# A change to a kernel

A Trainium2 kernel in raw Bass. Each change is traced through the code before it is run; then its result is given, and at the end why.

## The inputs

From the reference program:

~~~python
kernel_name = 'mk_decoder_postln_d2_seqx_r4_3f0a8c'
~~~

The reference program's inputs, by name, type and shape:

~~~text
x: float32 [8, 256, 512]
ctx_1024: float32 [8, 256, 256]
fside_BxSx2_0: float32 [8, 256, 2]
mask_BxS2_bf1: bool [8, 256]
L0_attn_Wq: float32 [2048, 512]
L0_attn_Wkv: float32 [256, 512]
L0_attn_Wkvh: float32 [32, 512]
L0_attn_Wg: float32 [32, 512]
L0_attn_Wout: float32 [512, 2048]
L0_xattn_Wq: float32 [512, 512]
L0_xattn_Wkv: float32 [256, 1024]
L0_xattn_Wout: float32 [512, 512]
L0_xattn_bout: float32 [512]
L0_ffn_gate_w: float32 [8, 512]
L0_ffn_w_up: float32 [1408, 512]
L0_ffn_w_gate: float32 [1408, 512]
L0_ffn_w_down: float32 [512, 1408]
L0_ffn_up_A: float32 [8, 16, 512]
L0_ffn_up_B: float32 [8, 1408, 16]
L0_ffn_gate_A: float32 [8, 16, 512]
L0_ffn_gate_B: float32 [8, 1408, 16]
L0_ffn_down_A: float32 [8, 16, 1408]
L0_ffn_down_B: float32 [8, 512, 16]
L1_attn_Wq: float32 [512, 512]
L1_attn_Wk: float32 [512, 128]
L1_attn_Wv: float32 [512, 128]
L1_attn_Wo: float32 [512, 512]
L1_attn_bo: float32 [512]
L1_xattn_Wq: float32 [512, 2048]
L1_xattn_Wk: float32 [256, 1024]
L1_xattn_Wv: float32 [256, 1024]
L1_xattn_Wo: float32 [2048, 512]
L1_ffn_w1: float32 [2048, 512]
L1_ffn_g1: float32 [512]
L1_ffn_w2: float32 [2048, 512]
L1_ffn_g2: float32 [512]
L1_ffn_w3: float32 [512, 2048]
L1_ffn_g3: float32 [2048]
~~~

## The kernel

This version passes the check below. Parts that the changes do not touch are left out, as marked.

~~~python
from contextlib import ExitStack
import numpy as np
import concourse.bass as bass
from concourse import mybir
F32 = mybir.dt.float32
F16 = mybir.dt.float16
BF16 = mybir.dt.bfloat16
U8 = mybir.dt.uint8
U32 = mybir.dt.uint32
ALU = mybir.AluOpType
ACT = mybir.ActivationFunctionType
X_AXIS = mybir.AxisListType.X
P = 128
B = 8
N = 256
NT = N // P
E = 512
KE = E // P
# ... lines 19 to 30 left out
class Steps:
    def __init__(self, eng, counter, b):
        self.eng, self.counter, self.b, self.n = eng, counter, b, 0
    def done(self, ins):
        ins.then_inc(self.counter.handle, 1)
        self.n += 1
        self.eng.wait_ge(*self.counter.count(self.b, self.n))
    def check(self):
        assert self.n == self.counter.per_seq, (self.n, self.counter.per_seq)
class Scope:
# ... lines 41 to 51 left out
    def sb(self, name, shape, dt):
        return self.stack.enter_context(self.nc.sbuf_tensor(f"{self.tag}_{name}", shape, dt))
    def counter(self, name, per_seq):
        self.counters.append(Counter(self.sem(name), per_seq))
        return self.counters[-1]
    def sem(self, name):
        self.sems.append(self.stack.enter_context(self.nc.semaphore(f"{self.tag}_{name}")))
        return self.sems[-1]
# ... lines 60 to 65 left out
def three(pe, out, a_hi, a_lo, b_hi, b_lo, first, last):
    pe.matmul(out, a_hi, b_hi, start=first, stop=False, skip_group_check=True)
    pe.matmul(out, a_hi, b_lo, start=False, stop=False, skip_group_check=True)
    return pe.matmul(out, a_lo, b_hi, start=False, stop=last, skip_group_check=True)
def load_and_split(nc, sc, G, pieces):
    flat = []
    for src, hi, lo in pieces:
# ... lines 73 to 76 left out
        for k0 in range(0, k, step):
            for c0 in range(0, n, width):
                at = (slice(None), slice(k0, min(k, k0 + step)), slice(c0, c0 + width))
                flat.append((src[at], hi[at], lo[at], p, at[1].stop - k0, width))
    NSTAGE = min(G.NSTAGE, len(flat))
    landed = [sc.sem(f"w_landed{i}") for i in range(NSTAGE)]
    hi_done, lo_done = sc.sem("w_hi"), sc.sem("w_lo")
    with nc.sbuf_tensor(f"{sc.tag}_stage", [P, NSTAGE, G.STAGE], F32) as stage, nc.Block() as block:
# ... lines 85 to 87 left out
        def _(sp):
            for i, (src, hi, lo, p, k, n) in enumerate(flat):
                if i >= NSTAGE:
                    sp.wait_ge(lo_done, i - NSTAGE + 1)
                sp.dma_start(staged(i, p, k, n), src).then_inc(landed[i % NSTAGE], 16)
        @block.scalar
        def _(act):
            for i, (src, hi, lo, p, k, n) in enumerate(flat):
                act.wait_ge(landed[i % NSTAGE], 16 * (i // NSTAGE + 1))
                act.copy(hi, staged(i, p, k, n)).then_inc(hi_done, 1)
        @block.vector
        def _(dve):
            for i, (src, hi, lo, p, k, n) in enumerate(flat):
                dve.wait_ge(hi_done, i + 1)
                dve.tensor_tensor(lo, staged(i, p, k, n), hi, ALU.subtract).then_inc(lo_done, 1)
# ... lines 103 to 123 left out
def x_low(dve, b, s, xT, banks):
    for n in range(NT):
        dve.wait_ge(*s.x_hi.count(b, n + 1))
        at = slice(n * P, (n + 1) * P)
        dve.tensor_tensor(xT[1][:, :, at], banks[n][:, :].rearrange("p (k t) -> p k t", k=KE), xT[0][:, :, at],
                          ALU.subtract).then_inc(s.x_lo.handle, 1)
# ... lines 130 to 149 left out
def normalize(dve, s, b, n, G):
    x_tile = G.x[:, bass.ds(b * NT + n, 1), :]
    dve.wait_ge(*s.rstd_ready.count(b, n + 1))
    dve.tensor_scalar(x_tile, G.r[:, n:n + 1, :], G.mv[:, n, 0:1], G.rstd[:, n:n + 1],
                      ALU.subtract, ALU.mult).then_inc(s.x_done.handle, 1)
# ... lines 155 to 163 left out
def attn0(nc, G, W):
    H, D = 16, 128
    QC = 4
    HC = H // QC
    NS = 2
    NPB = 3
    with Scope(nc, "a0") as sc:
# ... lines 171 to 199 left out
        prob = sc.sb("prob", [P, NPB, NT, N], F32)
# ... lines 201 to 203 left out
        pT = [sc.sb(f"pT{i}", [P, 2, NT, N], F16) for i in range(2)]
# ... lines 205 to 236 left out
        consts = sc.sem("consts")
        SB, Y = G.psS, G.psP
        sc.start_counters()
        with nc.Block() as block:
# ... lines 241 to 279 left out
            def _(pe):
# ... lines 281 to 286 left out
                for b in range(B):
# ... lines 288 to 331 left out
                    def scores(h):
                        if h >= NS:
                            pe.wait_ge(*s.e_ready.count(b, h - NS + 1))
                        S = SB[h % NS]
# ... lines 336 to 382 left out
            def _(act):
                x_high(act, 0, s, xT, G.psS)
                for b in range(B):
                    for n in range(NT):
                        act.wait_ge(*s.pr_ready.count(b, n + 1))
                        act.copy(v[0][:, n, :], G.psS[n][:, D:2 * D]).then_inc(s.v_hi.handle, 1)
# ... lines 389 to 408 left out
                    def expo(h):
                        act.wait_ge(*s.m_ready.count(b, h + 1))
                        if h >= NPB:
                            act.wait_ge(*s.t_ready.count(b, G_P + h - NPB + 1))
                        S, r = SB[h % NS], h % NPB
                        act.activation(prob[:, r, 0, 0:P], S[:, 0:P], ACT.Exp, bias=negmax[:, r, 0:1],
                                       accum_out=sums[:, r, 0:1])
                        act.activation(prob[:, r, 1, :], S[:, N:2 * N], ACT.Exp, bias=negmax[:, r, 1:2],
                                       accum_out=sums[:, r, 1:2]).then_inc(s.e_ready.handle, 1)
# ... lines 418 to 426 left out
                    def hi_o(h):
                        act.wait_ge(*s.o_ready.count(b, h + 1))
                        act.copy(oT[0][:, h, :], G.psO[h % 2][:, 0:N]).then_inc(s.o_hi.handle, 1)
# ... lines 430 to 438 left out
            def _(dve):
# ... lines 440 to 442 left out
                for b in range(B):
                    steps = Steps(dve, s.chain, b)
                    def lo(g, out_lo, out_hi, src):
                        dve.wait_ge(*s.t_hi.count(b, g + 1))
                        dve.tensor_tensor(out_lo, src, out_hi, ALU.subtract).then_inc(s.t_lo.handle, 1)
# ... lines 448 to 470 left out
                    def lo_q(j):
                        n, c = divmod(j, QC)
                        at = (slice(None), slice(c * HC, (c + 1) * HC), slice(n * P, (n + 1) * P))
# ... lines 474 to 498 left out
                    for j in range(8):
                        n, c = divmod(j, QC)
                        at = (slice(None), slice(c * HC, (c + 1) * HC), slice(n * P, (n + 1) * P))
                        lo(G_K + j, kT[1][at], kT[0][at], G.psT[j % 2][:, :].rearrange("p (k t) -> p k t", k=HC))
                    def rowmax(h):
                        S, r = SB[h % NS], h % NPB
                        dve.wait_ge(*s.s_ready.count(b, h + 1))
                        if h >= NPB:
                            dve.wait_ge(*s.e_ready.count(b, h - NPB + 1))
                        dve.tensor_reduce(negmax[:, r, 0:1], S[:, 0:P], X_AXIS, ALU.max, negate=True)
                        dve.tensor_reduce(negmax[:, r, 1:2], S[:, N:2 * N], X_AXIS, ALU.max, negate=True)\
                            .then_inc(s.m_ready.handle, 1)
# ... lines 511 to 539 left out
                    for n in range(NT):
                        normalize(dve, s, b, n, G)
                    steps.check()
# ... lines 543 to 554 stand in the diff
        @block.vector
        def _(dve):
            count = 0
            dve.wait_ge(landed, 16)
            for j in range(4):
                out = ang[:, 0, :, :].rearrange("p t (a j) -> p t a j", a=2)[:, :, :, j]
                last = dve.tensor_scalar(out, pos[:, :, :], float(np.float32(10000.0) ** np.float32(-j / 4)), None,
                                         ALU.mult)
            def then(ins):
                nonlocal count
                count += 1
                ins.then_inc(step, 1)
# ... lines 567 to 586 left out
        def _(act):
            act.wait_ge(step, 7)
            act.activation(trig[:, :, :, :], ang[:, :, :, :], ACT.Sin).then_inc(sin_done, 1)
def small_attention(nc, G, W, tag, H, D, KVH, causal, from_ctx, wq_dram, wkv_dram, wo_dram, bias_dram, at):
    GD = 4 * D
    HB = P // GD
    QB, KB = H // HB, KVH // HB
    KW = KVH * D
    VW = D + 1
# ... lines 596 to 602 stand in the diff
    SCALE = float(1.0 / np.sqrt(D))
    KSRC = KC if from_ctx else KE
    KH = H if HB > 1 else KVH
    with Scope(nc, tag) as sc:
        wq = [sc.sb(f"wq{i}", [P, KE, E], F16) for i in range(2)]
        wkv = [sc.sb(f"wkv{i}", [P, KSRC, 2 * KW], F16) for i in range(2)]
# ... lines 609 to 618 left out
        if from_ctx:
            xattn0_tables(nc, sc, G, W, rope)
        xT = [sc.sb(f"xT{i}", [P, KE, N], F16) for i in range(2)]
        oT = [sc.sb(f"oT{i}", [P, KE, N], F16) for i in range(2)]
        qS = sc.sb("qS", [P, 2, QB, N], F16)
# ... lines 624 to 632 stand in the diff
        SB, ST, OB, PB = G.psS, G.psT, G.psO, G.psP
        s = Names()
        s.bank_ready, s.bank_act, s.bank_dve = sc.sem("bank_ready"), sc.sem("bank_act"), sc.sem("bank_dve")
        s.hi_done, s.v_done = sc.sem("hi_done"), sc.sem("v_done")
        s.s_ready, s.m_done, s.slot_done = sc.sem("s_ready"), sc.sem("m_done"), sc.sem("slot_done")
# ... lines 638 to 646 stand in the diff
                   (("k", 0, KB), ("k", 1, KB), ("q", 0, QB), ("q", 1, QB)) for b0 in range(0, nb, 8)]
        assert len(sk_uses) == len(at["sk"])
        FIRST, LAST = -H, (B + 1) * H + 5
        def pieces_at(t):
            i, slot = divmod(t, H)
            out = []
            for kind, n in (("x", 0), ("x", 1), *kv_kinds, ("q", 0), ("q", 1)):
                if at[f"{kind}{n}"] == slot and 0 <= i + 1 < B:
                    out.append((kind, i + 1, n))
            for j, place in enumerate(at["sk"]):
                if place == slot and 0 <= i + 1 < B:
                    out.append(("sk", i + 1, j))
            for g in range(NG):
                b, rest = divmod(t - at["peak"] - g * GH, H)
                if rest == 0 and 0 <= b + 1 < B:
                    out.append(("peak", b + 1, g))
            for kind in ("o", "y"):
                for n in range(NT):
                    if at[f"{kind}{n}"] == slot and 0 <= i - 1 < B:
                        out.append((kind, i - 1, n))
            return out
# ... lines 668 to 674 stand in the diff
            for kind, b, n in pieces_at(t):
                who = frees_bank(kind, n)
# ... lines 677 to 683 stand in the diff
        def is_free(kind, b, n):
            return freed[use[kind, b, n]]
        def peak_head(t):
            b, h = divmod(t - at["S"], H)
            return (b + 1, h) if 0 <= b + 1 < B else None
# ... lines 689 to 694 stand in the diff
            return max(use["sk", b, j] for j, u in enumerate(sk_uses) if u[0] == kind)
        with nc.Block() as block:
            @block.sync
# ... lines 698 to 700 left out
                sp.wait_ge(s.landed, 16)
            @block.gpsimd
            def _(pool):
# ... lines 704 to 727 stand in the diff
                                pool.wait_ge(s.x_done, NT * (b - 1) + n + 1)
                            pool.tensor_tensor(G.r[:, n, :], G.x[:, b * NT + n, :], bias[:, :], ALU.add)\
                                .then_inc(s.r_biased, 1)
                    for kind, b, n in pieces_at(t - 3):
# ... lines 732 to 736 left out
            def _(pe):
                def project(b, kind, n):
# ... lines 739 to 741 left out
                    if kind in ("q", "kv"):
                        pe.wait_ge(*is_free("x", b, n))
# ... lines 744 to 754 left out
                                            G.x[:, b * NT + n, k * P:(k + 1) * P], G.ident[:, :])
                    last.then_inc(s.bank_ready, 1)
                def turn_stack(b, j):
# ... lines 758 to 763 stand in the diff
                    flat = st.rearrange("p h a d -> p (h a d)")
                    bank = bank_of("sk", b, j)[:, :].bitcast(F16)
                    for i in range(nb):
                        last = pe.transpose(bank[:, i * P:(i + 1) * P], flat[:, (b0 + i) * P:(b0 + i + 1) * P],
                                            G.ident_h[:, :])
                    last.then_inc(s.bank_ready, 1)
                def turn_peaks(b, g):
                    pe.wait_ge(s.slot_done, NG * b + g + 1)
                    bank = bank_of("peak", b, g)[:, :].bitcast(F16)
# ... lines 773 to 784 left out
                def output(b, n):
                    pe.wait_ge(*is_free("o", b, n))
# ... lines 787 to 793 left out
                def scores(b, h):
                    a = b * H + h
                    if h == 0:
                        for j in range(len(sk_uses)):
                            pe.wait_ge(*is_free("sk", b, j))
                    if a >= 2:
                        pe.wait_ge(s.m_done, a - 1)
                    S, first = SB[a % 2], 0
                    for n in range(NT):
                        w = (n + 1) * P if causal else N
                        last = pe.matmul(S[:, first:first + w], qS[:, b % 2, h // HB, n * P:(n + 1) * P],
                                         kS[:, b % 2, k_of(h), 0:w], start=True, stop=not causal,
                                         skip_group_check=True)
# ... lines 807 to 811 left out
                def scores_turned(b, h):
                    c = b * H + h
                    if h % GH == 0:
                        pe.wait_ge(*is_free("peak", b, h // GH))
                    if c >= 2:
                        pe.wait_ge(s.e_done, c - 1)
                    S = ST[c % 2]
                    for m in range(NT):
                        q0 = m * P if causal else 0
                        out = S[:, m * N:m * N + N - q0]
                        last = pe.matmul(out, kS[:, b % 2, k_of(h), m * P:(m + 1) * P], qS[:, b % 2, h // HB, q0:N],
                                         start=True, stop=not causal, skip_group_check=True)
                        if causal:
                            last = pe.matmul(S[:, m * N:m * N + P], G.causal[:, :], G.ident_b[:, :],
                                             start=False, stop=True, skip_group_check=True)
                    last.then_inc(s.st_ready, 1)
# ... lines 828 to 838 stand in the diff
                        out = OB[j % 2][:, (n * GH + h % GH) * VW:(n * GH + h % GH + 1) * VW]
# ... lines 840 to 849 stand in the diff
                    if 0 <= t < B * H:
                        scores_turned(*divmod(t, H))
                    if (found := pv_head(t)) is not None:
                        pv(*found)
                    for kind, b, n in pieces_at(t):
# ... lines 855 to 868 left out
            def move_stack(copy, b, j):
                kind, n, b0, nb = sk_uses[j]
                src = bank_of("sk", b, j)[:, :].bitcast(F16)[:, 0:nb * P].rearrange("p (k t) -> p k t", k=nb)
# ... lines 872 to 876 left out
                out = kS[:, b % 2, HB * b0:HB * (b0 + nb), rows].rearrange("p (j e) n -> p j e n", e=HB)
                copy(out[0:GD, :, 0, :], src[0:GD])
                return copy(out[GD:P, :, 1, :], src[GD:P])
            @block.scalar
            def _(act):
                def expo(b, h):
# ... lines 883 to 889 stand in the diff
                        act.wait_ge(s.bank_ready, use["peak", b - 2, NG - 1] + 1)
                def k_stack_is_free(b):
                    if b:
                        act.wait_ge(s.bank_ready, last_sk(b - 1, "k") + 1)
                def stack_hi(b, kind, n, src, scale):
                    heads = H if kind == "q" else KVH
                    out = q_stack[:, b % 2, n, :, 0:3:2, :] if kind == "q" else k_stack[:, n, :, 0:2, :]
                    view = src.rearrange("p (h d) -> p h d", d=D)
# ... lines 898 to 910 stand in the diff
                        if kind in ("x", "o", "v", "kv", "peak") or turned_stack or (kind == "q" and not from_ctx):
                            bank = bank_of(kind, b, n)
                            act.wait_ge(s.bank_ready, use[kind, b, n] + 1)
                        if kind in ("x", "o"):
                            if kind == "x" and b:
                                act.wait_ge(s.bank_ready, use["q" if from_ctx else "kv", b - 1, NT - 1] + 1)
                                act.wait_ge(s.bank_ready, use["q", b - 1, NT - 1] + 1)
                            if kind == "o" and b:
                                act.wait_ge(s.bank_ready, use["y", b - 1, NT - 1] + 1)
                            hi = xT[0] if kind == "x" else oT[0]
# ... lines 921 to 927 stand in the diff
                            value(b, n, bank[:, KW:2 * KW]).then_inc(s.v_done, 1)
                        elif kind == "q" and not from_ctx:
                            q_stack_is_free(b)
                            stack_hi(b, "q", n, bank[:, :], SCALE).then_inc(s.hi_done, 1)
                        elif turned_stack:
                            if b >= 2:
                                act.wait_ge(s.st_ready, H * (b - 1))
                            move_stack(act.copy, b, n).then_inc(s.bank_act, 1)
                        elif kind == "peak":
# ... lines 937 to 943 stand in the diff
                            stack_hi(b, kind, n, part[:, unit(b, kind, n) % 2, 0, :], 1.0).then_inc(s.rot_hi, 1)
            @block.vector
            def _(dve):
                chained = [0]
                def step(ins):
                    chained[0] += 1
                    ins.then_inc(s.chain, 1)
                    dve.wait_ge(s.chain, chained[0])
                def rowmax(b, h):
                    a = b * H + h
                    dve.wait_ge(s.s_ready, a + 1)
                    S = SB[a % 2][:, 0:EW].rearrange("p (r m) -> p r m", r=PIECES)
                    dve.tensor_reduce(peak[:, h, :], S, X_AXIS, ALU.max).then_inc(s.m_done, 1)
                def fill_slots(b, g):
                    heads = slice(g * GH, (g + 1) * GH)
                    dve.wait_ge(s.m_done, b * H + (g + 1) * GH)
                    if causal:
                        step(dve.tensor_tensor(peak[:, heads, 1], peak[:, heads, 1], peak[:, heads, 2], ALU.max))
                    dve.tensor_scalar(q_stack[:, b % 2, :, heads, 3, 0], peak[:, heads, 0:NT].rearrange("p h n -> p n h"),
                                      -1.0 / SHIFT, None, ALU.mult).then_inc(s.slot_done, 1)
                def rotate_parts(b, kind, n):
# ... lines 965 to 967 left out
                    if u >= 2:
                        dve.wait_ge(s.stack_ready, u - 1)
# ... lines 970 to 974 left out
                    out = part[:, u % 2, 1, :].rearrange("p (h j e) -> p h j e", j=D // 2, e=2)
                    sin = tab[:, 1, :, :].rearrange("p a (j e) -> p a j e", e=2)
                    dve.tensor_tensor(out[:, :, :, 0], pairs[:, :, :, 1],
                                      sin[:, :, :, 0].broadcast_to([P, H, D // 2]), ALU.mult)
                    dve.tensor_tensor(out[:, :, :, 1], pairs[:, :, :, 0],
# ... lines 980 to 985 stand in the diff
                    rows = slice(n * P, (n + 1) * P)
                    if kind in ("x", "o"):
                        hi, lo = xT if kind == "x" else oT
                        ins = dve.tensor_tensor(lo[:, :, rows], bank[:, :].rearrange("p (k t) -> p k t", k=KE),
                                                hi[:, :, rows], ALU.subtract)
                    elif kind == "q":
                        st = q_stack[:, b % 2, n, :, :, :]
# ... lines 993 to 1000 stand in the diff
                def rows_of(b, g):
                    j = NG * b + g
                    dve.wait_ge(s.pv_done, b * H + (g + 1) * GH)
                    O = OB[j % 2][:, 0:NT * GH * VW].rearrange("p (n h d) -> p n h d", n=NT, h=GH)
                    if j:
                        dve.wait_ge(s.rows_done, j)
                    dve.reciprocal(inv[:, :, :], O[:, :, :, D]).then_inc(s.inv_ready, 1)
                    dve.wait_ge(s.inv_ready, j + 1)
                    if g == 0 and b:
                        dve.wait_ge(s.bank_ready, use["o", b - 1, NT - 1] + 1)
                    dve.tensor_tensor(o_rows[:, :, g * GH * D:(g + 1) * GH * D].rearrange("p n (h d) -> p n h d", d=D),
                                      O[:, :, :, 0:D], inv[:, :, :].rearrange("p n (h a) -> p n h a", a=1)
                                      .broadcast_to([P, NT, GH, D]), ALU.mult).then_inc(s.rows_done, 1)
                def measure(b, n):
# ... lines 1015 to 1018 left out
                    dve.wait_ge(*is_free("y", b, n))
# ... lines 1020 to 1023 left out
                def normalize(b, n):
                    dve.wait_ge(s.rstd_ready, NT * b + n + 1)
                    dve.tensor_scalar(G.x[:, b * NT + n, :], G.r[:, n, :], G.mv[:, n, 0:1], G.rstd[:, n:n + 1],
                                      ALU.subtract, ALU.mult).then_inc(s.x_done, 1)
                if HB > 1:
# ... lines 1029 to 1043 stand in the diff
                        elif kind == "sk" and n % 2 == 0:
                            dve.wait_ge(s.bank_ready, use[kind, b, n] + 1)
                            if b >= 2:
                                dve.wait_ge(s.st_ready, H * (b - 1))
# ... lines 1048 to 1053 stand in the diff
                        if kind == "y":
                            normalize(b, n)
# ... lines 1056 to 1068 stand in the diff
    NE, R = 8, 16
    NU = 4
    with Scope(nc, "f0") as sc:
        def pair(name, shape):
            return [sc.sb(f"{name}{i}", shape, F16) for i in range(2)]
# ... lines 1074 to 1145 left out
        consts = sc.sem("consts")
        sc.start_counters()
        with nc.Block() as block:
# ... lines 1149 to 1178 left out
            def _(pe):
                turn_x(pe, 0, s, G, xcur, G.psS)
                for b in range(B):
# ... lines 1182 to 1194 left out
                    for n in range(NT):
                        at = slice(n * P, (n + 1) * P)
# ... lines 1197 to 1226 left out
                    for i in range(TH_ + 3):
# ... lines 1228 to 1234 left out
                        if i == 1:
                            pe.wait_ge(*s.wts_ready.count(b, 1))
                            pe.matmul(G.psO[1][:, 0:NE], G.ident_h[:, :], G.ident_h[:, 0:NE], start=True, stop=True)
                            for j in range(2):
                                for part in range(2):
                                    last = pe.matmul(G.psO[1][:, j * N:(j + 1) * N], row_pick[:, j, :],
                                                     wts[part][:, :], start=part == 0, stop=part == 1,
                                                     skip_group_check=True)
# ... lines 1243 to 1252 left out
                        if i >= 3:
# ... lines 1254 to 1261 left out
                            for n in range(NT):
                                at = slice(n * P, (n + 1) * P)
# ... lines 1264 to 1267 left out
                    for n in range(NT):
                        at = slice(n * P, (n + 1) * P)
# ... lines 1270 to 1272 left out
            def _(act):
                x_high(act, 0, s, xT, G.psS)
                for b in range(B):
# ... lines 1276 to 1281 left out
                    for i in range(TH_ + 2):
# ... lines 1283 to 1297 left out
                        if i >= 2:
# ... lines 1299 to 1301 left out
                            act.copy(chs[0][:, t % 2, :, :], ch[:, t % 2, :, :]).then_inc(s.ch_hi.handle, 1)
                    x_high(act, b + 1, s, xT, G.psS)
            @block.vector
            def _(dve):
                dve.wait_ge(consts, 32)
                x_low(dve, 0, s, xT, G.psS)
                for b in range(B):
# ... lines 1309 to 1343 left out
                    for i in range(TH_ + 2):
# ... lines 1345 to 1354 left out
                        if i >= 2:
                            t = i - 2
                            dve.wait_ge(*s.ch_hi.count(b, t + 1))
                            dve.tensor_tensor(chs[1][:, t % 2, :, :], ch[:, t % 2, :, :], chs[0][:, t % 2, :, :],
                                              ALU.subtract).then_inc(s.ch_lo.handle, 1)
# ... lines 1360 to 1372 left out
def xattn1(nc, G, W):
    H, KVH, D = 16, 8, 128
    NS, NPB = 2, 3
    SCALE = float(1.0 / np.sqrt(np.float32(D)))
    with Scope(nc, "c1") as sc:
# ... lines 1378 to 1392 left out
        prob = sc.sb("prob", [P, NPB, NT, N], F32)
# ... lines 1394 to 1396 left out
        pT = pair("pT", [P, 2, NT, N])
# ... lines 1398 to 1403 left out
        NQ, NK, NV = H // 2, KVH // 2, NT * 2
# ... lines 1405 to 1425 left out
        landed, masks_ready = sc.sem("landed"), sc.sem("masks_ready")
        SB, Y = G.psS, G.psP
        PR = [G.psO[0], G.psO[1], G.psP[0], G.psP[1]]
        sc.start_counters()
        with nc.Block() as block:
# ... lines 1431 to 1453 left out
            def _(pe):
# ... lines 1455 to 1461 left out
                for b in range(B):
                    ctx_at = bass.ds(b * N, N)
                    for i in range(NPR):
# ... lines 1465 to 1475 left out
                        elif i < NK + NV:
                            n, cc = divmod(i - NK, 2)
                            at = bass.ds(b * N + n * P, P)
# ... lines 1479 to 1492 left out
                    def scores(h):
                        if h >= NS:
                            pe.wait_ge(*s.e_ready.count(b, h - NS + 1))
                        S, hk = SB[h % NS], h // 2
# ... lines 1497 to 1501 left out
                        pe.matmul(S[:, :].rearrange("p (n m) -> p n m", n=NT), ones_b[:, :], hidden, start=False,
                                  stop=True, skip_group_check=True).then_inc(s.s_ready.handle, 1)
# ... lines 1504 to 1539 left out
            def _(act):
                act.wait_ge(masks_ready, 4)
                x_high(act, 0, s, xT, G.psS)
                for b in range(B):
# ... lines 1544 to 1557 left out
                    def expo(h):
                        act.wait_ge(*s.m_ready.count(b, h + 1))
                        if h >= NPB:
                            act.wait_ge(*s.t_ready.count(b, h - NPB + 1))
                        S, r = SB[h % NS], h % NPB
                        for n in range(NT):
                            last = act.activation(prob[:, r, n, :], S[:, n * N:(n + 1) * N], ACT.Exp,
                                                  bias=negmax[:, r, n:n + 1], accum_out=sums[:, r, n:n + 1])
                        last.then_inc(s.e_ready.handle, 1)
# ... lines 1567 to 1572 left out
                    def hi_o(h):
                        act.wait_ge(*s.o_ready.count(b, h + 1))
                        act.copy(oT[0][:, h, :], G.psO[h % 2][:, 0:N]).then_inc(s.o_hi.handle, 1)
# ... lines 1576 to 1584 left out
            def _(dve):
# ... lines 1586 to 1595 left out
                for b in range(B):
                    steps = Steps(dve, s.chain, b)
                    dve.wait_ge(*s.seen_ready.count(b, 1))
                    for i in range(NPR):
# ... lines 1600 to 1602 left out
                        if i < NK:
                            at = (slice(None), slice(2 * i, 2 * i + 2), slice(None))
# ... lines 1605 to 1610 left out
                        else:
                            j = i - NK - NV
                            at = (slice(None), slice(2 * j, 2 * j + 2), slice(None))
                            last = dve.scalar_tensor_tensor(qT[1][at], two, SCALE, qT[0][at], ALU.mult, ALU.subtract)
                        last.then_inc(s.pr_lo.handle, 1)
                    def rowmax(h):
                        dve.wait_ge(*s.s_ready.count(b, h + 1))
                        if h >= NPB:
                            dve.wait_ge(*s.e_ready.count(b, h - NPB + 1))
                        dve.tensor_reduce(negmax[:, h % NPB, :], SB[h % NS][:, :].rearrange("p (n m) -> p n m", n=NT),
                                          X_AXIS, ALU.max, negate=True).then_inc(s.m_ready.handle, 1)
# ... lines 1622 to 1626 left out
                    def lo_p(h):
                        dve.wait_ge(*s.t_hi.count(b, h + 1))
                        dve.tensor_tensor(pT[1][:, h % 2, :, :], G.psT[h % 2][:, :].rearrange("p (m n) -> p m n", m=NT),
                                          pT[0][:, h % 2, :, :], ALU.subtract).then_inc(s.t_lo.handle, 1)
# ... lines 1631 to 1649 left out
def ternary_weights(nc, sc, G, drams, out, c127):
    WORDS = 8192
    with ExitStack() as stack:
        raw = stack.enter_context(nc.sbuf_tensor("f1_raw", [P, 3, WORDS], F32))
        def small(name, shape):
            return stack.enter_context(nc.sbuf_tensor(f"f1_{name}", shape, F32))
        part = small("part", [P, 3, 16])
# ... lines 1657 to 1660 left out
        sem = {k: sc.sem(k) for k in ("raw0", "raw1", "raw2", "w_step", "total_done", "logs_done", "signs_done", "abs_done")}
# ... lines 1662 to 1708 left out
def ffn1(nc, G, W):
# ... lines 1710 to 1713 left out
    with Scope(nc, "f1") as sc:
# ... lines 1715 to 1772 left out
        with nc.Block() as block:
# ... lines 1774 to 1788 left out
            def _(pool):
# ... lines 1790 to 1796 left out
                for b in range(B):
                    for j in range(NJ):
                        n, c = divmod(j, NCH)
                        pool.wait_ge(*s.h_ready.count(b, j + 1))
                        at = slice(c * E, (c + 1) * E)
# ... lines 1802 to 2006 left out
def build(nc, W, out, layers=6):
    with ExitStack() as stack:
        G = Names()
        G.STAGE, G.NSTAGE = 1024, 14
        def sb(name, shape, dt):
            return stack.enter_context(nc.sbuf_tensor(name, shape, dt))
# ... lines 2013 to 2026 left out
        bank = lambda name: stack.enter_context(nc.psum_tensor(name, [P, 512], F32))
# ... lines 2028 to 2069 left out
        ang = np.arange(N, dtype=np.float32)[:, None] * inv.astype(np.float32)[None, :]
# ... lines 2071 to 2083 left out
    for name, value in host.items():
        value = np.ascontiguousarray(value)
# ... lines 2086 to 2092 left out
~~~

## The check

Each version is built for the chip and then run in the instruction-level simulator with its race detector on. The run must end, and the outputs must be finite and agree with the reference within bounds. A version can fail by a data race, a semaphore race, a deadlock, NaN or inf, wrong values, a read of memory that it has not written, or a refusal by the build. The simulator fills memory that was never written with NaN and refuses most reads of bytes that still belong to an earlier tile.

## Change 1, to the kernel above

~~~diff
--- before.py
+++ after.py
@@ -543,12 +543,10 @@
 def xattn0_tables(nc, sc, G, W, rope):
     TWO_PI_HI, TWO_PI_LO = 6.28125, 2 * np.pi - 6.28125
     ROUND = float(1.5 * 2 ** 23)
-    pos = sc.sb("pos", [P, B * NT, 2], F32)
-    ang = sc.sb("ang", [P, 2, B * NT, 8], F32)
-    turns = sc.sb("turns", [P, 2, B * NT, 8], F32)
-    trig = sc.sb("trig", [P, 2, B * NT, 8], F32)
     landed, step, sin_done = sc.sem("pos_landed"), sc.sem("tab_step"), sc.sem("sin_done")
-    with nc.Block() as block:
+    with (nc.sbuf_tensor("c0_pos", [P, B * NT, 2], F32) as pos, nc.sbuf_tensor("c0_ang", [P, 2, B * NT, 8], F32) as ang,
+          nc.sbuf_tensor("c0_turns", [P, 2, B * NT, 8], F32) as turns,
+          nc.sbuf_tensor("c0_trig", [P, 2, B * NT, 8], F32) as trig, nc.Block() as block):
         @block.sync
         def _(sp):
             sp.dma_start(pos[:, :, :], W["fside"].rearrange("b (n p) a -> p (b n) a", p=P)).then_inc(landed, 16)
@@ -596,7 +594,8 @@
     NG = 4
     GH = H // NG
     GB = GH // HB
-    NPX = 5
+    NPX, NPH = 3, 6
+    NV = 2 if from_ctx else 3
     PIECES = 3 if causal else 2
     EW = 3 * P if causal else 2 * N
     SHIFT = 1024.0
@@ -624,9 +623,10 @@
         kS = sc.sb("kS", [P, 2, KH, N], F16)
         q_stack = sc.sb("q_stack", [P, 2, NT, H, 4, D], F16)
         k_stack = sc.sb("k_stack", [P, NT, KVH, 4, D], F16)
-        v_ones = sc.sb("v_ones", [P, 2, NT, KVH, VW], F32)
+        v_ones = [sc.sb(f"v_ones{i}", [P, NV, NT, KVH, VW], F16) for i in range(2)]
         part = sc.sb("part", [P, 2, 2, E], F32) if from_ctx else None
         prob = sc.sb("prob", [P, NPX, EW], F32)
+        pT = [sc.sb(f"pT{i}", [P, NPH, EW], F16) for i in range(2)]
         peak = sc.sb("peak", [P, H, PIECES], F32)
         inv = sc.sb("inv", [P, NT, GH], F32)
         o_rows = sc.sb("o_rows", [P, NT, E], F32)
@@ -638,9 +638,10 @@
         s.st_ready, s.e_done, s.pv_done, s.rows_done = (
             sc.sem("st_ready"), sc.sem("e_done"), sc.sem("pv_done"), sc.sem("rows_done"))
         s.rot_parts, s.rot_ready, s.rot_hi = sc.sem("rot_parts"), sc.sem("rot_ready"), sc.sem("rot_hi")
-        s.stack_ready, s.inv_ready = sc.sem("stack_ready"), sc.sem("inv_ready")
+        s.slot_clear, s.stack_ready, s.inv_ready = sc.sem("slot_clear"), sc.sem("stack_ready"), sc.sem("inv_ready")
         s.r_biased, s.chain, s.var_ready, s.rstd_ready, s.x_done = (
             sc.sem("r_biased"), sc.sem("chain"), sc.sem("var_ready"), sc.sem("rstd_ready"), sc.sem("x_done"))
+        s.p_hi_dve, s.p_hi_act, s.p_lo = sc.sem("p_hi_dve"), sc.sem("p_hi_act"), sc.sem("p_lo")
         s.zeroed, s.landed = sc.sem("zeroed"), sc.sem("bias_landed")
         kv_kinds = (("k", 0), ("k", 1), ("v", 0), ("v", 1)) if from_ctx else (("kv", 0), ("kv", 1))
         sk_uses = [(kind, n, b0, min(8, nb)) for kind, n, nb in
@@ -668,7 +669,7 @@
         def frees_bank(kind, n):
             if kind == "sk":
                 return "act" if n % 2 else "dve"
-            return "act" if kind in ("v", "peak") else "dve"
+            return "act" if kind == "peak" else "dve"
         use, freed, hi_at, v_at = {}, [], {}, {}
         freed_by = {"act": 0, "dve": 0}
         for t in range(FIRST, LAST):
@@ -677,7 +678,7 @@
                 freed_by[who] += 1
                 use[kind, b, n] = len(freed)
                 freed.append((s.bank_act if who == "act" else s.bank_dve, freed_by[who]))
-                if kind in ("x", "o", "kv") or (kind == "q" and not from_ctx):
+                if kind in ("x", "o", "v", "kv") or (kind == "q" and not from_ctx):
                     hi_at[kind, b, n] = len(hi_at) + 1
         def bank_of(kind, b, n):
             return PB[use[kind, b, n] % 2]
@@ -689,6 +690,13 @@
         def pv_head(t):
             b, h = divmod(t - at["PV"], H)
             return (b, h) if 0 <= b < B else None
+        def p_high(c):
+            return (s.p_hi_act if c % 2 else s.p_hi_dve), c // 2 + 1
+        def round_p(eng, copy, c):
+            eng.wait_ge(s.e_done, c + 1)
+            if c >= NPH:
+                eng.wait_ge(s.pv_done, c - NPH + 1)
+            copy(pT[0][:, c % NPH, :], prob[:, c % NPX, :]).then_inc(p_high(c)[0], 1)
         def unit(b, kind, n):
             return 4 * b + (0 if kind == "k" else 2) + n
         def last_sk(b, kind):
@@ -704,24 +712,37 @@
                 pool.memset(q_stack[:, :, :, :, 3, :], 0.0).then_inc(s.zeroed, 1)
                 pool.memset(k_stack[:, :, :, 3, 1:D], 0.0).then_inc(s.zeroed, 1)
                 pool.memset(k_stack[:, :, :, 3, 0:1], SHIFT).then_inc(s.zeroed, 1)
-                pool.memset(v_ones[:, :, :, :, D:VW], 1.0).then_inc(s.zeroed, 1)
-                def rotate(b, kind, n):
+                pool.memset(v_ones[0][:, :, :, :, D:VW], 1.0).then_inc(s.zeroed, 1)
+                pool.memset(v_ones[1][:, :, :, :, D:VW], 0.0).then_inc(s.zeroed, 1)
+                def add_parts(b, kind, n):
                     u = unit(b, kind, n)
                     pool.wait_ge(s.rot_parts, u + 1)
                     c, sn = part[:, u % 2, 0, :], part[:, u % 2, 1, :]
                     pool.tensor_tensor(c, c, sn, ALU.add).then_inc(s.rot_ready, 1)
+                def stack_lo(b, kind, n):
+                    u = unit(b, kind, n)
                     pool.wait_ge(s.rot_hi, u + 1)
                     out, hi = (q_stack[:, b % 2, n, :, 1, :], q_stack[:, b % 2, n, :, 0, :]) if kind == "q" else \
                         (k_stack[:, n, :, 2, :], k_stack[:, n, :, 0, :])
-                    pool.tensor_tensor(out, c.rearrange("p (h d) -> p h d", d=D), hi, ALU.subtract)
                     if kind == "q":
-                        pool.memset(q_stack[:, b % 2, n, :, 3, 0:1], 0.0)
-                    pool.drain().then_inc(s.stack_ready, 1)
+                        pool.memset(q_stack[:, b % 2, n, :, 3, 0:1], 0.0).then_inc(s.slot_clear, 1)
+                    pool.tensor_tensor(out, part[:, u % 2, 0, :].rearrange("p (h d) -> p h d", d=D), hi, ALU.subtract)\
+                        .then_inc(s.stack_ready, 1)
+                def low_p(c):
+                    pool.wait_ge(*p_high(c))
+                    pool.tensor_tensor(pT[1][:, c % NPH, :], prob[:, c % NPX, :], pT[0][:, c % NPH, :], ALU.subtract)\
+                        .then_inc(s.p_lo, 1)
                 pool.wait_ge(s.landed, 16)
                 for t in range(FIRST, LAST):
-                    for kind, b, n in pieces_at(t - 2):
-                        if from_ctx and kind in ("q", "k"):
-                            rotate(b, kind, n)
+                    if 0 <= t - 2 < B * H:
+                        low_p(t - 2)
+                    if from_ctx:
+                        for kind, b, n in pieces_at(t - 2):
+                            if kind in ("q", "k"):
+                                add_parts(b, kind, n)
+                        for kind, b, n in pieces_at(t - 4):
+                            if kind in ("q", "k"):
+                                stack_lo(b, kind, n)
                     for kind, b, n in pieces_at(t - 1):
                         if kind == "o":
                             if b:
@@ -758,6 +779,8 @@
                     kind, n, b0, nb = sk_uses[j]
                     if from_ctx:
                         pe.wait_ge(s.stack_ready, unit(b, kind, n) + 1)
+                        if kind == "q":
+                            pe.wait_ge(s.slot_clear, NT * b + n + 1)
                     else:
                         pe.wait_ge(*is_free("q" if kind == "q" else "kv", b, n))
                     st = q_stack[:, b % 2, n, :, :, :] if kind == "q" else k_stack[:, n, :, :, :]
@@ -828,11 +851,9 @@
                 def pv(b, h):
                     g, c = h // GH, b * H + h
                     j = NG * b + g
-                    pe.wait_ge(s.e_done, c + 1)
-                    if h == 0 and from_ctx:
-                        pe.wait_ge(*is_free("v", b, NT - 1))
-                    elif h == 0:
-                        pe.wait_ge(s.v_done, NT * (b + 1))
+                    pe.wait_ge(s.p_lo, c + 1)
+                    if h == 0:
+                        pe.wait_ge(*is_free("v" if from_ctx else "kv", b, NT - 1))
                     if h % GH == 0 and j >= 2:
                         pe.wait_ge(s.rows_done, j - 1)
                     for n in range(NT):
@@ -840,10 +861,12 @@
                         ms = range(n + 1 if causal else NT)
                         for m in ms:
                             q0 = m * N + n * P - (m * P if causal else 0)
-                            last = pe.matmul(out, prob[:, c % NPX, q0:q0 + P], v_ones[:, b % 2, m, h * KVH // H, :],
-                                             start=m == 0, stop=m == ms[-1], skip_group_check=True)
+                            hk = h * KVH // H
+                            last = three(pe, out, pT[0][:, c % NPH, q0:q0 + P], pT[1][:, c % NPH, q0:q0 + P],
+                                         v_ones[0][:, b % NV, m, hk, :], v_ones[1][:, b % NV, m, hk, :],
+                                         m == 0, m == ms[-1])
                     last.then_inc(s.pv_done, 1)
-                pe.wait_ge(s.zeroed, 6 if HB > 1 else 4)
+                pe.wait_ge(s.zeroed, 7 if HB > 1 else 5)
                 for t in range(FIRST, LAST):
                     if (found := peak_head(t)) is not None:
                         scores(*found)
@@ -883,7 +906,7 @@
                     c = b * H + h
                     act.wait_ge(s.st_ready, c + 1)
                     if c >= NPX:
-                        act.wait_ge(s.pv_done, c - NPX + 1)
+                        act.wait_ge(s.p_lo, c - NPX + 1)
                     act.activation(prob[:, c % NPX, :], ST[c % 2][:, 0:EW], ACT.Exp).then_inc(s.e_done, 1)
                 def q_stack_is_free(b):
                     if b >= 2:
@@ -898,13 +921,11 @@
                     act.mul(out[:, :, 0, :], view, scale)
                     return act.mul(out[:, :, 1, :], view, scale)
                 def value(b, n, src):
-                    if b >= 2:
-                        act.wait_ge(s.pv_done, H * (b - 1))
-                    return act.copy(v_ones[:, b % 2, n, :, 0:D], src.rearrange("p (h d) -> p h d", d=D))
-                act.wait_ge(s.zeroed, 6 if HB > 1 else 4)
+                    if b >= NV:
+                        act.wait_ge(s.pv_done, H * (b - NV + 1))
+                    return act.copy(v_ones[0][:, b % NV, n, :, 0:D], src.rearrange("p (h d) -> p h d", d=D))
+                act.wait_ge(s.zeroed, 7 if HB > 1 else 5)
                 for t in range(FIRST, LAST):
-                    if 0 <= t < B * H:
-                        expo(*divmod(t, H))
                     for kind, b, n in pieces_at(t - 1):
                         rows = slice(n * P, (n + 1) * P)
                         turned_stack = kind == "sk" and n % 2
@@ -921,7 +942,7 @@
                             act.copy(hi[:, :, rows], bank[:, :].rearrange("p (k t) -> p k t", k=KE))\
                                 .then_inc(s.hi_done, 1)
                         elif kind == "v":
-                            value(b, n, bank[:, 0:KW]).then_inc(s.bank_act, 1)
+                            value(b, n, bank[:, 0:KW]).then_inc(s.hi_done, 1)
                         elif kind == "kv":
                             k_stack_is_free(b)
                             stack_hi(b, "k", n, bank[:, 0:KW], 1.0).then_inc(s.hi_done, 1)
@@ -937,7 +958,11 @@
                             act.copy(qS[:, b % 2, GB * n:GB * (n + 1), :],
                                      bank[:, :].bitcast(F16).rearrange("p (i t) -> p i t", i=GB)[:, :, 0:N])\
                                 .then_inc(s.bank_act, 1)
-                    for kind, b, n in pieces_at(t - 2):
+                    if 0 <= t < B * H:
+                        expo(*divmod(t, H))
+                    if 0 <= t - 1 < B * H and (t - 1) % 2:
+                        round_p(act, act.copy, t - 1)
+                    for kind, b, n in pieces_at(t - 3):
                         if from_ctx and kind in ("q", "k"):
                             act.wait_ge(s.rot_ready, unit(b, kind, n) + 1)
                             (q_stack_is_free if kind == "q" else k_stack_is_free)(b)
@@ -980,6 +1005,10 @@
                                       sin[:, :, :, 1].broadcast_to([P, H, D // 2]), ALU.mult).then_inc(s.bank_dve, 1)
                     dve.wait_ge(*is_free(kind, b, n))
                     dve.memset(G.junk[:, :], 0.0).then_inc(s.rot_parts, 1)
+                def low_value(b, n, src):
+                    at = (slice(None), b % NV, n, slice(None), slice(0, D))
+                    return dve.tensor_tensor(v_ones[1][at], src.rearrange("p (h d) -> p h d", d=D), v_ones[0][at],
+                                             ALU.subtract)
                 def low(b, kind, n):
                     bank = bank_of(kind, b, n)
                     dve.wait_ge(s.hi_done, hi_at[kind, b, n])
@@ -993,8 +1022,11 @@
                         dve.memset(st[:, :, 3, 0:1], 0.0)
                         ins = dve.scalar_tensor_tensor(st[:, :, 1, :], bank[:, :].rearrange("p (h d) -> p h d", d=D),
                                                        SCALE, st[:, :, 0, :], ALU.mult, ALU.subtract)
+                    elif kind == "v":
+                        ins = low_value(b, n, bank[:, 0:KW])
                     else:
                         dve.wait_ge(s.v_done, NT * b + n + 1)
+                        low_value(b, n, bank[:, KW:2 * KW])
                         ins = dve.tensor_tensor(k_stack[:, n, :, 2, :], bank[:, 0:KW].rearrange("p (h d) -> p h d", d=D),
                                                 k_stack[:, n, :, 0, :], ALU.subtract)
                     ins.then_inc(s.bank_dve, 1)
@@ -1029,15 +1061,10 @@
                     halves = kS[:, :, :, :].rearrange("p c (j e) n -> p c j e n", e=HB)
                     dve.memset(halves[GD:P, :, :, 0, :], 0.0).then_inc(s.zeroed, 1)
                     dve.memset(halves[0:GD, :, :, 1, :], 0.0).then_inc(s.zeroed, 1)
-                dve.wait_ge(s.zeroed, 6 if HB > 1 else 4)
+                dve.wait_ge(s.zeroed, 7 if HB > 1 else 5)
                 for t in range(FIRST, LAST):
-                    if (found := peak_head(t)) is not None:
-                        b, h = found
-                        rowmax(b, h)
-                        if h % GH == GH - 1:
-                            fill_slots(b, h // GH)
                     for kind, b, n in pieces_at(t - 1):
-                        if kind in ("x", "o", "kv") or (kind == "q" and not from_ctx):
+                        if kind in ("x", "o", "v", "kv") or (kind == "q" and not from_ctx):
                             low(b, kind, n)
                         elif kind in ("q", "k"):
                             rotate_parts(b, kind, n)
@@ -1048,6 +1075,13 @@
                             move_stack(dve.tensor_copy, b, n).then_inc(s.bank_dve, 1)
                         elif kind == "y":
                             measure(b, n)
+                    if (found := peak_head(t)) is not None:
+                        b, h = found
+                        rowmax(b, h)
+                        if h % GH == GH - 1:
+                            fill_slots(b, h // GH)
+                    if 0 <= t - 1 < B * H and (t - 1) % 2 == 0:
+                        round_p(dve, dve.tensor_copy, t - 1)
                     if (found := pv_head(t - 1)) is not None and found[1] % GH == GH - 1:
                         rows_of(found[0], found[1] // GH)
                     for kind, b, n in pieces_at(t - 4):
@@ -1056,13 +1090,13 @@
 def xattn0(nc, G, W):
     small_attention(nc, G, W, "c0", 32, 16, 32, False, True, W["L0_xattn_Wq"], W["L0_xattn_Wkv"], W["L0_xattn_Wout"],
                     W["L0_xattn_bout"],
-                    {"k0": 0, "k1": 1, "x0": 2, "x1": 3, "q0": 4, "q1": 6, "o0": 7, "o1": 8, "y0": 10, "y1": 15,
-                     "v0": 17, "v1": 19, "sk": [7, 8, 9, 10, 12, 13, 14, 15], "S": 18, "peak": 27, "PV": 3})
+                    {"k0": 0, "k1": 1, "x0": 2, "x1": 4, "q0": 5, "q1": 7, "o0": 8, "o1": 9, "y0": 17, "y1": 20,
+                     "v0": 24, "v1": 26, "sk": [6, 8, 10, 11, 12, 13, 14, 15], "S": 18, "peak": 27, "PV": 5})
 def attn1(nc, G, W):
     small_attention(nc, G, W, "a1", 16, 32, 4, True, False, W["L1_attn_Wq"], W["L1_attn_Wkv"], W["L1_attn_Wo"],
                     W["L1_attn_bo"],
-                    {"x0": 0, "x1": 0, "kv0": 1, "kv1": 2, "q0": 3, "q1": 4, "o0": 7, "o1": 8, "y0": 11, "y1": 13,
-                     "sk": [3, 4, 5, 5, 6, 7], "S": 9, "peak": 14, "PV": 3})
+                    {"x0": 0, "x1": 0, "kv0": 1, "kv1": 2, "q0": 3, "q1": 4, "o0": 5, "o1": 6, "y0": 11, "y1": 12,
+                     "sk": [4, 5, 7, 7, 8, 8], "S": 10, "peak": 14, "PV": 5})
 def ffn0(nc, G, W):
     HID = 1408
     TH_ = HID // P
~~~

### Trace

1. The hunks in order.
- `xattn0_tables`: `pos`, `ang`, `turns`, `trig` become tensors that live only for the block.
- Constants: `NPX` 5 to 3, `NPH` 6, `NV` 2 (c0) or 3 (a1).
- Buffers: `v_ones` becomes an fp16 pair; `pT` is a new fp16 pair of 6 slots.
- Semaphores: `slot_clear`, `p_hi_dve`, `p_hi_act`, `p_lo`.
- Kind "v": its bank is now freed by the vector engine and it has a `hi_at` entry.
- `p_high` and `round_p` are new.
- Pool: one more memset, `rotate` split into `add_parts` and `stack_lo`, `low_p` added.
- PE: a `slot_clear` wait, new `pv` waits, `three` with fp16 operands, zeroed counts 7 and 5.
- Scalar: `expo` waits on `p_lo`, pieces move before `expo`, `round_p` on odd c, `stack_hi` at t-3.
- Vector: `low_value`, pieces before `rowmax`, `round_p` on even c.
- Both slot tables.

2. Does a freed table tensor get reused too early? `nc.Block() as block` is the last item of the `with`, so the block closes first, as in `load_and_split`. `pos` is waited for by `dve.wait_ge(landed, 16)`. The four share the block's lifetime; `rope` comes from outside.

3. Space in c0. `prob` goes from 5·512·4 = 10240 to 6144 bytes. `pT` adds 2·6·512·2 = 12288. `v_ones` was 2·2·32·17·4 = 8704 and is 2·4352 = 8704. The tables free 128 + 3·1024 = 3200. Steady growth is 4992 bytes. KC and the globals are left out, so the total cannot be formed.

4. Zeroed counts. The pool memsets are `q_stack`, `k_stack` twice, `v_ones[0]` and `v_ones[1]`: 5. With HB = 2 the vector engine adds 2, giving 7. These match all three waits. The ones and zeros lie in columns D:VW, disjoint from what `value` and `low_value` write.

5. Probability ring: is each slot reused safely? For c = 3, `expo` waits `p_lo >= 1`, so `low_p(0)` has read prob slot 0. `low_p(0)` itself waited on `p_high(0)`, so `round_p` has read it too. For c = 6, `round_p` waits `pv_done >= 1` before writing pT[0] slot 0. `low_p(6)` writes pT[1] slot 0 only after `p_hi_dve >= 4`, which inherits that wait. For c = 255, `p_hi_act >= 128`; odd c from 1 to 255 make exactly 128. Each semaphore has one incrementing engine. `pe.wait_ge(s.p_lo, c + 1)` covers both halves.

6. Can that ring hang? `expo(c)` is at t = c, `round_p(c)` at c+1, `low_p(c)` at c+2, `pv(c)` at c+5. `expo(c)` needs `low_p(c-3)` from c-1. `round_p(c)` needs `pv(c-6)` from c-1. `pv(c)` needs the pool's c+2. Every edge points to an earlier trip.

7. Kind "v". Scalar copies hi and increments `hi_done` in `pieces_at(t - 1)` order, the order in which `hi_at` was numbered. From-context q does not use `hi_done`. `low` waits for it, then reads the same bank, so the two engines do not meet there. `low_value` takes bank columns 0:512 and increments `bank_dve` in list order, which agrees with `frees_bank`. Is v slot b%2 still read? `value` waits `pv_done >= 32(b-1)`, covering batch b-2. It runs at 32(b-1)+25, while the last needed `pv` ran at 32(b-1)+4. The write to `v_ones[1]` follows through `hi_done`.

8. Kind "kv" in a1: `v_done` is dropped from `pv`, which now waits `is_free("kv", b, 1)`. The vector engine waits `v_done >= NT*b+n+1`, issues `low_value` without an increment, then the k subtraction with `bank_dve`. Does that increment cover the first write? The Trainium skill's TRN2 PSUM page states that the VectorE queue is strict FIFO, and its VectorE page says that a next op does not start until the pipe empties. The second instruction's completion thus follows the first's write. Slot b%3 waits `pv_done >= 16(b-2)`, covering batch b-3.

9. The split rotation. Units are k0 = 0, k1 = 1, q0 = 2, q1 = 3 at slots 0, 1, 5, 7. `rotate_parts(q0)` at t = 6 waits `stack_ready >= 1`; `stack_lo(k0)` is at t = 4. q1 at 8 needs k1's, at 5. `stack_hi` at t-3 waits `rot_ready` from t-2; `stack_lo` at t-4 waits `rot_hi`. `stack_lo` reads `part` written by pool's own add: the chain `rot_ready`, scalar, `rot_hi` orders it.

10. The drain is gone: is the pool memset of `q_stack[..., 3, 0:1]` finished before use? It has its own `slot_clear`, and `turn_stack` waits `NT*b+n+1` of it besides `stack_ready`. `fill_slots` writes that column only after `m_done`, which follows `scores`, the sk frees, and that wait. The older column's reader is closed by `q_stack_is_free` before `rot_hi`.

11. c0 slots. sk k0 at 6 needs pool's 4; the last sk is at 15, freed at 16, before S = 18. Peak slots are 27, 3, 11, 19. Slot 8 holds sk and o0, slot 11 sk and a peak: two each, for two banks. Frees come at the next trip's start, before `rowmax` or `expo`. The last rows of a batch come at vector trip 5 of the next; o0 is at 8. y1 at 20 normalizes at 24; for batch 7 that is 280, below LAST = 293.

12. a1 slots. o0 at slot 5 is tight: the last `pv` is at trip 4 and `rows_of` ends vector trip 5. Does vector trip 5 need PE's pieces of trip 5? Its pieces are those of 4, its `rowmax` needs `scores`, which PE issues before pieces, and `round_p(4)` needs scalar trip 4. No cycle. sk at 8 is freed at 9, scores start at 10. The peak at slot 10 is copied at 11, needed at 12. The final y1 is at 140, normalized at 144, below 149.

13. Values and operands. Exponentials lie near 1 or below, so fp16 hi and lo halves hold them. `three` sums hi·hi, hi·lo and lo·hi with start only at m = 0; each (n, h) group ends before the next starts, so clearing the bank's bits costs nothing. Pool's new instructions touch SBUF only.

14. The printed lines close every suspicion. The riskiest new access is pool's write of pT[1] slot c%6, closed by `eng.wait_ge(s.pv_done, c - NPH + 1)` ahead of `p_high`. What remains open is the space total and the omitted lines. The forecast is a pass.

Verdict before the run: it passes the check (chance of passing: 82 in 100).

### Result

The version passed the check. It also gave the right result on a Trainium2 chip.

## Why change 1 passed

A near version deadlocked:

~~~text
DeadlockException: Deadlock detected!
simulate(): machine quiescent with 21 timeline(s) still parked — deadlock:
  core 0 I-30821: parked on SemWait { wait: SyncWait { sync_type: semaphore, id: 127, ant_name: Some("a1_p_hi_act"), wait_mode: sem_ge_imm, wait_value: Some(9), wait_reg: None }, receive_overhead_ns: 35 }
  core 0 I-31806: parked on SemWait { wait: SyncWait { sync_type: semaphore, id: 149, ant_name: Some("a1_bank_dve"), wait_mode: sem_ge_imm, wait_value: Some(21), wait_reg: None }, receive_overhead_ns: 12 }
[cut]
~~~

From that version to this one:

~~~diff
--- before.py
+++ after.py
@@ -596,4 +596,5 @@
     GB = GH // HB
     NPX, NPH = 3, 6
+    NV = 2 if from_ctx else 3
     PIECES = 3 if causal else 2
     EW = 3 * P if causal else 2 * N
@@ -623,5 +624,5 @@
         q_stack = sc.sb("q_stack", [P, 2, NT, H, 4, D], F16)
         k_stack = sc.sb("k_stack", [P, NT, KVH, 4, D], F16)
-        v_ones = [sc.sb(f"v_ones{i}", [P, 2, NT, KVH, VW], F16) for i in range(2)]
+        v_ones = [sc.sb(f"v_ones{i}", [P, NV, NT, KVH, VW], F16) for i in range(2)]
         part = sc.sb("part", [P, 2, 2, E], F32) if from_ctx else None
         prob = sc.sb("prob", [P, NPX, EW], F32)
@@ -863,5 +864,5 @@
                             hk = h * KVH // H
                             last = three(pe, out, pT[0][:, c % NPH, q0:q0 + P], pT[1][:, c % NPH, q0:q0 + P],
-                                         v_ones[0][:, b % 2, m, hk, :], v_ones[1][:, b % 2, m, hk, :],
+                                         v_ones[0][:, b % NV, m, hk, :], v_ones[1][:, b % NV, m, hk, :],
                                          m == 0, m == ms[-1])
                     last.then_inc(s.pv_done, 1)
@@ -921,7 +922,7 @@
                     return act.mul(out[:, :, 1, :], view, scale)
                 def value(b, n, src):
-                    if b >= 2:
-                        act.wait_ge(s.pv_done, H * (b - 1))
-                    return act.copy(v_ones[0][:, b % 2, n, :, 0:D], src.rearrange("p (h d) -> p h d", d=D))
+                    if b >= NV:
+                        act.wait_ge(s.pv_done, H * (b - NV + 1))
+                    return act.copy(v_ones[0][:, b % NV, n, :, 0:D], src.rearrange("p (h d) -> p h d", d=D))
                 act.wait_ge(s.zeroed, 7 if HB > 1 else 5)
                 for t in range(FIRST, LAST):
@@ -1006,5 +1007,5 @@
                     dve.memset(G.junk[:, :], 0.0).then_inc(s.rot_parts, 1)
                 def low_value(b, n, src):
-                    at = (slice(None), b % 2, n, slice(None), slice(0, D))
+                    at = (slice(None), b % NV, n, slice(None), slice(0, D))
                     return dve.tensor_tensor(v_ones[1][at], src.rearrange("p (h d) -> p h d", d=D), v_ones[0][at],
                                              ALU.subtract)
~~~

The place that could most easily break is the reuse of a `v_ones` slot in a1. kv0 of batch 2 is projected at trip 17 and copied by scalar at trip 18. With two slots, `value` waits there for `pv_done >= 16`, given by pv of head 15, which PE issues at trip 15 + 5 = 20.

PE cannot get that far. After kv1, the slot-2 peak at trip 18 takes kv0's bank. `bank_dve` reaches 21 exactly at kv0 of batch 2: 9 frees in each of batches 0 and 1, two for x, then kv0. The vector engine makes that free only after `v_done`, which the parked scalar copy would give. So scalar, PE and vector wait in a ring. I-31806 is likely PE at that wait. I-30821, waiting for `a1_p_hi_act` 9, is likely pool's `low_p(17)`: `round_p(17)` stands behind the same scalar copy.

`NV = 2 if from_ctx else 3` breaks the ring: batch 2 does not wait, and batch 3 at trip 34 needs `pv_done >= 16`, given at trip 20. In c0 two slots suffice, since v0 is copied at 32(b-1)+25 and the last reader runs at 32(b-1)+4. The rule comes from the code: fixed per-engine order plus the message's deadlock.

The trace in hindsight. The trip count that decides was made for c0 only (step 7); step 8 checked which batch a1's wait covers, not when PE issues its last `pv`. So the main deadlock risk was left unclosed, and step 14's "The printed lines close every suspicion" is false.

Step 6 is false in "Every edge points to an earlier trip": `expo(c)` also waits `st_ready >= c + 1`, given by PE in the same trip c.

Step 8 is false in "a next op does not start until the pipe empties": the same VectorE page says an op that is not held starts earlier and denies a visibility fence.

Step 13's "Exponentials lie near 1 or below" is a guess; step 3 formed no total, since the lines it needs are left out. The pass settles the space, and on these inputs the values, on simulator and chip.

To carry over. When a pipeline's consumer is delayed (here `pv` from 3 to 5 trips), recount for each kernel's slot table whether every ring-reuse wait names work its engine issues in an earlier trip, and whether that engine can reach it without the waiter.
